# A change to a kernel

A Trainium2 kernel in raw Bass. Each change is traced through the code before it is run; then its result is given, and at the end why.

## The inputs

From the reference program:

~~~python
kernel_name = 'mk_audio_tower_d1_tok_audfeat1024_r4_4cb25a'
~~~

The reference program's inputs, by name, type and shape:

~~~text
x: float32 [32, 375, 256]
L0_tok_Wv: float32 [256, 256]
L0_tok_bv: float32 [256]
L0_tok_Wo: float32 [256, 256]
L0_tok_bo: float32 [256]
L0_tok_decay_w: float32 [32]
L0_attn_wq: float32 [256, 256]
L0_attn_bq: float32 [256]
L0_attn_wk: float32 [256, 256]
L0_attn_bk: float32 [256]
L0_attn_wv: float32 [256, 256]
L0_attn_bv: float32 [256]
L0_attn_wo: float32 [256, 256]
L0_attn_bo: float32 [256]
L0_ffn_router_w: float32 [256, 16]
L0_ffn_wg_r: float32 [16, 256, 64]
L0_ffn_wu_r: float32 [16, 256, 64]
L0_ffn_wd_r: float32 [16, 64, 256]
L0_ffn_wg_s: float32 [2, 256, 128]
L0_ffn_wu_s: float32 [2, 256, 128]
L0_ffn_wd_s: float32 [2, 128, 256]
~~~

## The kernel

This version passes the check below. Parts that the changes do not touch are left out, as marked.

~~~python
from contextlib import ExitStack
import concourse.bass as bass
from concourse import mybir
F32 = mybir.dt.float32
F32R = mybir.dt.float32r
BF16 = mybir.dt.bfloat16
U32 = mybir.dt.uint32
ALU = mybir.AluOpType
ACT = mybir.ActivationFunctionType
AX = mybir.AxisListType
P = 128
BANK = 512
# ... lines 13 to 16 left out
        self.B, self.S_in, self.D = x.shape
        self.TAPS = decay_w.shape[0]
        self.S = self.S_in + 1
# ... lines 20 to 22 left out
        self.NT = -(-self.S // P)
        self.T = [min(P, self.S - P * t) for t in range(self.NT)]
# ... lines 25 to 27 left out
        self.NS = wg_s.shape[0]
        self.RC = self.E * self.MR // P
        assert (self.D, self.NT, self.KC, self.HD, self.TAPS) == (256, 3, 2, 16, 32)
        assert self.E * self.MR == 8 * P and self.NS == 2 and wg_s.shape[2] == P
def wait_alone(eng, semaphore, value, passed):
    eng.wait_ge(semaphore, value)
    eng.sem_inc(passed, 1)
def attention_phase(nc, sem, sh, h2_dram, x, tok_Wv, tok_bv, tok_Wo, tok_bo, decay_w,
                    wq, bq, wk, bk, wv, bv, wo, bo):
    S, D, NT, T, B = sh.S, sh.D, sh.NT, sh.T, sh.B
# ... lines 38 to 43 left out
    with ExitStack() as ctx:
        def sb(name, shape, dt=F32):
            return ctx.enter_context(nc.sbuf_tensor(name, shape, dt))
        bank = [ctx.enter_context(nc.psum_tensor(f"bank{i}", [P, BANK], F32)) for i in range(8)]
# ... lines 48 to 56 left out
        w_mix = [sb(f"w_mix_{s}", [P, 2, D], F32R) for s in ("hi", "lo")]
        w_q = [sb(f"w_q_{s}", [P, 2, D], F32R) for s in ("hi", "lo")]
        w_k = [sb(f"w_k_{s}", [P, 2, D], F32R) for s in ("hi", "lo")]
        w_v = [sb(f"w_v_{s}", [P, 2, D], F32R) for s in ("hi", "lo")]
# ... lines 61 to 67 left out
        mixed = [sb(f"mixed_{s}", [P, 2, S], F32R) for s in ("hi", "lo")]
# ... lines 69 to 76 left out
        nT = [[sb(f"normedT{p}_{s}", [P, 2, S], F32R) for s in ("hi", "lo")] for p in range(2)]
        q_flat = [sb(f"q_flat_{s}", [P, 2, S], F32R) for s in ("hi", "lo")]
        k_flat = [sb(f"k_flat_{s}", [P, 2, S], F32R) for s in ("hi", "lo")]
# ... lines 80 to 83 left out
        maxT = [sb(f"maxT_{s}", [8, 2, S], F32R) for s in ("hi", "lo")]
# ... lines 85 to 88 left out
        passed_dve, passed_pool, passed_sp = (sem(f"passed_{e}") for e in ("dve", "pool", "sp"))
# ... lines 90 to 130 left out
        with nc.Block() as block:
# ... lines 132 to 143 left out
            def _(eng):
                def load(dst, src):
                    eng.dma_start(dst, src).then_inc(s_load, 16)
# ... lines 147 to 211 left out
            def _(eng):
                chain = [0]
                def link(ins):
                    chain[0] += 1
                    ins.then_inc(v_chain, 1)
# ... lines 217 to 227 left out
                for n, scale in (("wq", sh.HD ** -0.5), ("wk", 1.0)):
                    for e in range(2):
                        for h in range(2):
                            for k in range(2):
                                dst = perm[n][:, k, 128 * e + 64 * h:128 * e + 64 * h + 64]
                                src = raw[n][:, k, 128 * h:128 * h + 128].rearrange("p (j e f) -> p j e f", j=4, e=2)
# ... lines 234 to 251 left out
        LOOP_FROM, LOOPS = 1, (B - 6) // 2
        DENSE = 16
        class Step:
            def __init__(self, b, i, first_dense):
                self.b, self.i, self.first = b, i, first_dense
                self.real = b + 2 * i if isinstance(i, int) else b
                self.mix = 0 <= self.real + 3 < B
                self.front = 0 <= self.real + 2 < B
                self.maxima = 0 <= self.real + 1 < B
                self.attend = 0 <= self.real < B
                self.finish = 0 <= self.real - 1 < B
                names = self.names(self.real)
                self.dense = {n: first_dense + k for k, n in enumerate(names)}
                self.after = first_dense + len(names)
            @staticmethod
            def names(b):
                mix, front, maxima, attend, finish = (0 <= b + d < B for d in (3, 2, 1, 0, -1))
                return (["hid0", "hid1"] * front + ["maxT1"] * attend + ["nT0", "nT1"] * front
                        + ["out0", "out1"] * finish + ["q0", "q1", "k0", "k1"] * front
                        + ["val0", "maxT0", "val1"] * maxima + ["conv0", "conv1"] * mix)
            def at(self, stage_shift, per, c):
                return (self.b + stage_shift) * per + c + self.i * (2 * per)
            def turn(self, stage_shift, per=1, c=0):
                n = self.b + stage_shift
                return (n // 2) * per + c + self.i * per
            def product(self, name):
                k = self.dense[name]
                return k % 2, k + self.i * (2 * DENSE)
            def read_before(self, name):
                names = self.names(self.real - 1)
                return self.first - len(names) + names.index(name) + 1 + self.i * (2 * DENSE)
        def run_steps(eng, step_fn):
            at = 0
            for b in range(FIRST, LOOP_FROM):
                s = Step(b, 0, at)
                step_fn(s)
                at = s.after
            with eng.Fori(0, LOOPS) as i:
                for b in (LOOP_FROM, LOOP_FROM + 1):
                    s = Step(b, i, at)
                    assert s.after - at == DENSE
                    step_fn(s)
                    at = s.after
            for b in range(LOOP_FROM + 2, LAST - 2 * (LOOPS - 1) + 1):
                s = Step(b, LOOPS - 1, at)
                step_fn(s)
                at = s.after
        assert LOOP_FROM + 2 * LOOPS + 2 < B
# ... lines 300 to 302 left out
        with nc.Block() as block:
            @block.tensor
            def _(eng):
# ... lines 306 to 310 left out
                def close(ins):
                    ins.then_inc(dense_done, 1)
# ... lines 313 to 324 left out
                def conv(st, j):
                    if j == 0:
                        eng.wait_ge(x_loaded[(st.b + 1) % 2], st.turn(3, 32, 32))
                    ps = open_bank(st, f"conv{j}")
                    xs = x_in[(st.b + 1) % 2]
                    for t in range(NT):
                        n = min(BAND, S - t * P)
                        kk = sh.T_in[t]
                        last = eng.matmul(ps[:, t * P:t * P + n], xs[0:kk, t, j * P:(j + 1) * P],
# ... lines 334 to 336 left out
                def by_token(st, name, tiles, lhs, rhs):
                    ps = open_bank(st, name)
                    for n, t in enumerate(tiles):
                        tok = slice(t * P, t * P + T[t])
                        last = split_rows(ps, ps[0:T[t], n * D:(n + 1) * D],
                                          [([lhs[0][:, k, tok], lhs[1][:, k, tok]],
# ... lines 343 to 348 left out
                def normed_T(st, j):
                    ps = open_bank(st, f"nT{j}")
                    if j == 0:
                        eng.wait_ge(normed_done, st.at(2, NT, NT))
                    for t in range(NT):
                        last = eng.transpose(ps[:, t * P:t * P + T[t]], normed[0:T[t], t, j * P:(j + 1) * P],
                                             ident[0:T[t], 0:T[t]])
                    close(last)
                def query_key(st, name, j, w):
                    ps = open_bank(st, f"{name}{j}")
# ... lines 359 to 361 left out
                    src = nT[st.b % 2]
                    close(split_product(ps[:, 0:S], [([w[0][:, k, j * P:(j + 1) * P], w[1][:, k, j * P:(j + 1) * P]],
                                                      [src[0][:, k, :], src[1][:, k, :]]) for k in range(2)]))
                def values(st, n):
                    by_token(st, f"val{n}", [(0, 1), (2,)][n], nT[(st.b + 1) % 2], w_v)
                def out_rows_(st, n):
                    if n == 0:
                        eng.wait_ge(attn_done, st.at(-1, 2, 2))
                    ps = open_bank(st, f"out{n}")
                    for m, t in enumerate([(0, 1), (2,)][n]):
                        for k in range(2):
                            last = eng.matmul(ps[0:T[t], m * D:(m + 1) * D], attnT[:, k, t * P:t * P + T[t]],
# ... lines 374 to 376 left out
                def max_T(st, half, shift):
                    ps = open_bank(st, f"maxT{half}")
                    eng.wait_ge(max_taken, st.at(shift, GROUPS * UNITS, 2 * UNITS * (half + 1)))
                    for t in range(NT):
                        last = eng.transpose(ps[0:8, t * P:t * P + T[t]], neg_max[0:T[t], t, half, :],
                                             ident[0:T[t], 0:T[t]])
                    close(last)
                def scores_for_max(st, g, u):
                    n = g * UNITS + u
                    par = n % 2
                    if u == 0 and g % 2 == 0:
                        eng.wait_ge(rows_loaded[(st.b + 1) % 2][g // 2], st.turn(1, 192, 192))
                    if not (st.b + 1 == 0 and isinstance(st.i, int) and n < 2):
                        eng.wait_ge(max_taken, st.at(1, GROUPS * UNITS, n - 1))
                    ps = bank_max[par]
# ... lines 392 to 395 left out
                    for m, j in enumerate(heads):
                        slot = 4 * (g // 2) + j
                        eng.matmul(ps[0:T[t], m * w:(m + 1) * w],
# ... lines 399 to 402 left out
                    dst = ps[0:d, 0:len(heads) * w].rearrange("q (m w) -> q m w", w=w)[:, :, t * P:t * P + d]
                    eng.matmul(dst, ident_bf[0:d, 0:d], causal[0:d, 0:len(heads), 0:d], start=False, stop=True,
                               skip_group_check=True).then_inc(max_scores, 1)
                def scores_for_exp(st, g, u):
                    n = g * UNITS + u
                    par = n % 2
                    if u == 0 and g % 2 == 0:
                        eng.wait_ge(max_loaded[st.b % 2][g // 2], st.turn(0, 64, 64))
                    if not (st.b == 0 and isinstance(st.i, int) and n < 2):
                        eng.wait_ge(exp_done, st.at(0, GROUPS * UNITS, n - 1))
                    ps = bank_exp[par]
# ... lines 414 to 417 left out
                    for m, j in enumerate(heads):
                        slot = 4 * (g // 2) + j
                        last = eng.matmul(ps[0:T[t], m * w:(m + 1) * w],
# ... lines 421 to 424 left out
                def products_with_values(st, g, shift, t):
                    par = (st.b + shift) % 2
# ... lines 427 to 429 left out
                    if e == 0 and t == 0 and not (st.b == 0 and isinstance(st.i, int) and g == 0):
                        eng.wait_ge(attn_done, st.at(shift, 2, g // 2))
                    eng.wait_ge(probs_masked, st.at(shift, GROUPS * NT, g * NT + t + 1))
# ... lines 433 to 443 left out
                def step(st):
                    for n in range(GROUPS * UNITS):
# ... lines 446 to 454 left out
                        if 2 <= u < 2 + NT:
                            if g == 0 and st.finish:
# ... lines 457 to 461 left out
                        if st.finish and n in (8, 9):
# ... lines 463 to 475 left out
            def _(eng):
                def take_hi(st, name, dst, rows=P, bias=None):
                    par, k = st.product(name)
                    eng.wait_ge(dense_done, k + 1)
                    src = bank_dense[par][0:rows, 0:S]
                    if bias is None:
                        ins = eng.activation(dst, src, ACT.Copy)
                    else:
                        ins = eng.activation(dst, src, ACT.Identity, bias=bias)
                    ins.then_inc(dense_hi, 1)
                def exps(st, g, u):
                    n = g * UNITS + u
                    if u == 0 and not (isinstance(st.i, int) and st.b == 0 and g < 2):
# ... lines 489 to 496 left out
                def step(st):
                    for n in range(GROUPS * UNITS):
# ... lines 499 to 505 left out
                        if st.front and n in (11, 12):
                            if n == 11:
                                if not (isinstance(st.i, int) and st.b == -2):
                                    for h in range(2):
                                        eng.wait_ge(rows_loaded[(st.b + 1) % 2][h], st.turn(1, 192, 192))
# ... lines 511 to 519 left out
            def _(eng):
                HI = ["maxT1", "nT0", "nT1", "q0", "q1", "k0", "k1", "maxT0", "conv0", "conv1"]
                def take_lo(st, name, dst, hi, rows=P, bias=None):
                    par, k = st.product(name)
                    eng.wait_ge(dense_hi, st.hi_at + [m for m in HI if m in st.dense].index(name) + 1)
                    src = bank_dense[par][0:rows, 0:S]
                    if bias is None:
                        ins = eng.tensor_tensor(dst, src, hi.bitcast(F32), ALU.subtract)
                    else:
                        ins = eng.scalar_tensor_tensor(out=dst, in0=src, scalar=bias, in1=hi.bitcast(F32),
                                                       op0=ALU.add, op1=ALU.subtract)
                    ins.then_inc(dense_read, 1)
                def maxima(st, g, u):
# ... lines 533 to 537 left out
                    src = bank_max[n % 2][0:T[t], 0:len(heads) * w].rearrange("q (m w) -> q m w", w=w)
                    first = 4 * e + heads[0]
                    dst = neg_max[0:T[t], t, hf, first:first + len(heads)]
                    eng.tensor_reduce(dst, src, AX.X, ALU.max, negate=True).then_inc(max_taken, 1)
                def hid_out(st, n):
                    par, k = st.product(f"hid{n}")
                    if n == 0 and not (isinstance(st.i, int) and st.b < 0):
                        eng.wait_ge(resid_done, st.at(0, NT, NT))
                    eng.wait_ge(dense_done, k + 1)
                    for m, t in enumerate([(0, 1), (2,)][n]):
                        last = eng.tensor_tensor(hid[st.b % 2][0:T[t], t, :], bank_dense[par][0:T[t], m * D:(m + 1) * D],
                                                 bias_mix[0:T[t], :], ALU.add)
# ... lines 550 to 558 left out
                def values(st, n):
                    par, k = st.product(f"val{n}")
                    eng.wait_ge(dense_done, k + 1)
                    for m, t in enumerate([(0, 1), (2,)][n]):
                        dst = val[(st.b + 1) % 2][0:T[t], t, :, :].rearrange("k a (q f) -> k a q f", q=4)[:, :, 0::3, :]
                        src = bank_dense[par][0:T[t], m * D:(m + 1) * D].rearrange("k (a e f) -> k a e f", e=2, f=16)
                        b = bias_v[0:T[t], :].rearrange("k (a e f) -> k a e f", e=2, f=16)
                        last = eng.tensor_tensor(dst, src, b, ALU.add)
                    last.then_inc(dense_read, 1)
                def out_sum(st, n):
                    if n == 0:
                        eng.wait_ge(resid_done, st.at(-1, NT, NT))
                        if not (isinstance(st.i, int) and st.b - 1 < 2):
                            eng.wait_ge(stored[(st.b - 1) % 2], st.turn(-3, 32, 32))
                    par, k = st.product(f"out{n}")
                    eng.wait_ge(dense_done, k + 1)
                    for m, t in enumerate([(0, 1), (2,)][n]):
                        last = eng.tensor_tensor(out_rows[(st.b - 1) % 2][0:T[t], t, :],
                                          bank_dense[par][0:T[t], m * D:(m + 1) * D],
                                          resid[(st.b - 1) % 2][0:T[t], t, :], ALU.add)
                    last.then_inc(dense_read, 1)
                def normalise(st, half, shift, piece):
                    if piece == 0:
                        eng.wait_ge(pv_done, st.at(shift, GROUPS, 2 * half + 2))
                    cols = slice(piece * (S // 2), (piece + 1) * (S // 2))
                    eng.reciprocal(recip[:, cols], bank_sum[:, cols]).then_inc(s_recip, 1)
                    if piece == 1:
                        eng.wait_ge(s_recip, st.at(shift, 4, 2 * half + 2))
                        eng.tensor_tensor(attnT[:, half, :], bank_attn[:, 0:S], recip[:, :], ALU.mult)\
                            .then_inc(attn_done, 1)
                def step(st):
                    for n in range(GROUPS * UNITS):
# ... lines 591 to 599 left out
                        if n in (5, 6) and st.finish:
# ... lines 601 to 604 left out
                        if st.finish and n in (9, 10):
# ... lines 606 to 629 left out
            def _(eng):
# ... lines 631 to 637 left out
                def norm(st):
                    wait_alone(eng, moments_done, st.at(2, NT, NT), passed_pool)
                    for t in range(NT):
                        eng.tensor_scalar(var_eps[0:T[t], t:t + 1], moments[0:T[t], t, 1:2], EPS, None,
                                          ALU.add).then_inc(s_pool, 1)
                    eng.wait_ge(s_pool, st.at(2, 2 * NT, NT))
                    for t in range(NT):
                        eng.tensor_tensor(rstd[0:T[t], t:t + 1], var_eps[0:T[t], t:t + 1],
                                          minus_half[0:T[t], t:t + 1], ALU.pow).then_inc(s_pool, 1)
                    wait_alone(eng, s_pool, st.at(2, 2 * NT, 2 * NT), passed_pool)
                    for t in range(NT):
                        eng.tensor_scalar(normed[0:T[t], t, :], hid[st.b % 2][0:T[t], t, :],
                                          moments[0:T[t], t, 0:1], rstd[0:T[t], t:t + 1],
                                          ALU.subtract, ALU.mult).then_inc(normed_done, 1)
                def residual(st):
                    par = (st.b + 1) % 2
                    eng.wait_ge(dense_read, st.read_before("hid1"))
                    if st.finish:
                        _, k = st.product("out1")
                        eng.wait_ge(dense_read, k + 1)
                    for t in range(NT):
                        eng.tensor_tensor(resid[par][0:T[t], t, :], hid[par][0:T[t], t, :],
                                          bias_o[0:T[t], :], ALU.add).then_inc(resid_done, 1)
                def step(st):
                    if st.front:
                        norm(st)
# ... lines 664 to 671 left out
            def _(eng):
                def load_x(st):
                    for shift in (3, 4, 5) if st.b == FIRST else (5,):
                        if isinstance(st.i, int) and st.b + shift + 2 * st.i >= B:
                            continue
                        par = (st.b + shift) % 2
                        if shift == 5:
                            _, k = st.product("conv1")
                            wait_alone(eng, dense_done, k + 1, passed_sp)
                        n = st.b + shift + 2 * st.i
# ... lines 682 to 684 left out
                        eng.dma_start(x_in[par][0:sh.T_in[-1], NT - 1, :], x[n, full:, :])\
                            .then_inc(x_loaded[par], 16)
                def rows(st, half):
                    par = st.b % 2
                    if half == 0:
                        _, k = st.product("k1")
                        wait_alone(eng, dense_read, k + 1, passed_sp)
# ... lines 692 to 700 left out
                def max_rows(st, half, shift):
                    par = (st.b + shift) % 2
# ... lines 703 to 709 left out
                def store(st):
# ... lines 711 to 714 left out
                    wait_alone(eng, dense_read, k + 1, passed_sp)
# ... lines 716 to 718 left out
                def step(st):
                    if st.attend:
                        max_rows(st, 1, 0)
                    if st.finish:
                        store(st)
                    if st.front:
                        rows(st, 0)
                    if st.maxima:
                        max_rows(st, 0, 1)
                    if st.mix:
                        load_x(st)
                    if st.front:
                        rows(st, 1)
                run_steps(eng, step)
                for par in range(2):
                    eng.wait_ge(stored[par], 32 * (B // 2))
def expert_phase(nc, sem, sh, h2_dram, out, router_w, wg_r, wu_r, wd_r, wg_s, wu_s, wd_s):
# ... lines 736 to 742 stand in the diff
        def sb(name, shape, dt=F32):
            return ctx.enter_context(nc.sbuf_tensor(name, shape, dt))
        bank = [ctx.enter_context(nc.psum_tensor(f"ebank{i}", [P, BANK], F32)) for i in range(8)]
        bank_gate, bank_up, bank_y, bank_prep = bank[0:2], bank[2:4], bank[4:6], bank[6:8]
        ident = sb("e_ident", [P, P])
        minus_half = sb("e_minus_half", [P, NT])
        expert_no = sb("expert_no", [P, NT, E])
        w_gate = [sb(f"w_gate_{s}", [P, 2, C, P], F32R) for s in ("hi", "lo")]
        w_up = [sb(f"w_up_{s}", [P, 2, C, P], F32R) for s in ("hi", "lo")]
        w_down = [sb(f"w_down_{s}", [P, C, D], F32R) for s in ("hi", "lo")]
        w_router = [sb(f"w_router_{s}", [P, 2, E], F32R) for s in ("hi", "lo")]
        raw_gate = sb("raw_gate", [P, 2, C, P])
        raw_up = sb("raw_up", [P, 2, C, P])
        raw_down = sb("raw_down", [P, C, D])
        raw_router = sb("raw_router", [P, 2, E])
        h2 = [sb(f"h2_{p}", [P, NT, D]) for p in range(2)]
        y_rows = [sb(f"y_rows{p}", [P, NT, D]) for p in range(2)]
        normed = sb("e_normed", [P, NT, D])
# ... lines 761 to 764 left out
        nT = [[sb(f"e_normedT{p}_{s}", [P, 2, S], F32R) for s in ("hi", "lo")] for p in range(2)]
# ... lines 766 to 778 left out
        comb_all = [sb(f"comb_all{p}", [P, RC, S]) for p in range(2)]
        tanh = [sb(f"tanh{p}", [P, S]) for p in range(2)]
        gated = [sb(f"gated{p}", [P, S]) for p in range(2)]
        hidden = [sb(f"hidden{p}", [P, S]) for p in range(2)]
        weighted = [sb(f"weighted{p}", [P, S]) for p in range(2)]
        hid_hi = [sb(f"hid_hi{p}", [P, S], F32R) for p in range(RING)]
        hid_lo = [sb(f"hid_lo{p}", [P, S], F32R) for p in range(RING)]
        comb_dram = [nc.dram_tensor(f"comb_dram{p}", [E, S], F32, kind="Internal").ap() for p in range(2)]
        w_loaded = sem("w_loaded")
        passed_dve, passed_pool, passed_sp = (sem(f"e_passed_{e}") for e in ("dve", "pool", "sp"))
# ... lines 789 to 791 left out
        h2_loaded = [sem(f"h2_loaded{p}") for p in range(2)]
        comb_stored = [sem(f"comb_stored{p}") for p in range(2)]
        comb_loaded = [sem(f"comb_loaded{p}") for p in range(2)]
        y_stored = [sem(f"y_stored{p}") for p in range(2)]
# ... lines 796 to 798 left out
        e_normed_done = sem("e_normed_done")
# ... lines 800 to 802 left out
        route = sem("route")
        route_exp = sem("route_exp")
        gate_done = sem("gate_done")
        up_done = sem("up_done")
        tanh_done = sem("tanh_done")
        gated_done = sem("gated_done")
        hidden_done = sem("hidden_done")
        weighted_done = sem("weighted_done")
# ... lines 811 to 817 stand in the diff
            def _(eng):
                def load(dst, src):
                    eng.dma_start(dst, src).then_inc(w_loaded, 16)
                for raw_, routed, shared in ((raw_gate, wg_r, wg_s), (raw_up, wu_r, wu_s)):
                    for k in range(2):
                        for e2 in range(2):
                            load(raw_[:, k, 0:RC, sh.MR * e2:sh.MR * (e2 + 1)],
                                 routed.rearrange("(c e) (k p) m -> e k p c m", e=2, k=2)[e2, k])
                        load(raw_[:, k, RC:C, :], shared.rearrange("n (k p) m -> k p n m", k=2)[k])
                load(raw_down[:, 0:RC, :], wd_r.rearrange("(c e) m d -> (e m) c d", e=2))
                load(raw_down[:, RC:C, :], wd_s.rearrange("n m d -> m n d"))
                load(raw_router[:, :, :], router_w.rearrange("(k p) e -> p k e", k=2))
# ... lines 830 to 840 left out
            def _(eng):
                eng.wait_ge(w_loaded, 16 * 15)
                n = 0
                for full, (hi, lo) in ((raw_gate, w_gate), (raw_up, w_up), (raw_down, w_down),
                                       (raw_router, w_router)):
                    n += 1
                    if len(full.shape) == 4:
                        full, hi, lo = (a[:, :, :, :] for a in (full, hi, lo))
                    else:
                        full, hi, lo = (a[:, :, :] for a in (full, hi, lo))
                    eng.tensor_copy(hi, full).then_inc(w_chain, 1)
                    eng.wait_ge(w_chain, n)
                    eng.tensor_tensor(lo, full, hi.bitcast(F32), ALU.subtract)
        LOOPS = (B - 2) // 2
        class Step:
            def __init__(self, n, i):
# ... lines 857 to 864 stand in the diff
                return ((self.n + shift) // 2) * per + c + self.i * per
            def early(self, n):
                return isinstance(self.i, int) and self.i == 0 and self.n < n
        def run_steps(eng, step_fn):
# ... lines 869 to 884 stand in the diff
                def split3(out, pairs, first):
                    terms = [(a[i], m[j]) for a, m in pairs for i, j in ((0, 0), (0, 1), (1, 0))]
                    for n, (a, m) in enumerate(terms):
                        last = eng.matmul(out, a, m, start=(first and n == 0), stop=(n == len(terms) - 1),
                                          skip_group_check=True)
                    return last
                def open_prep(st, c):
                    if not (st.n == -1 and c < 2):
                        eng.wait_ge(prep_read, st.at(1, 4, c - 1))
                def normed_T(st):
                    for j in range(2):
                        open_prep(st, j)
                        if j == 0:
                            eng.wait_ge(e_normed_done, st.at(1, NT, NT))
# ... lines 899 to 902 left out
                def router(st):
                    eng.wait_ge(prep_read, st.at(1, 4, 2))
                    src = nT[(st.n + 1) % 2]
                    for t in range(NT):
                        tok = slice(t * P, t * P + T[t])
                        last = split3(bank_prep[0][0:T[t], t * E:(t + 1) * E],
                                      [([src[0][:, k, tok], src[1][:, k, tok]],
# ... lines 910 to 912 left out
                    open_prep(st, 3)
                    eng.wait_ge(route, st.at(1, ROUTE, ROUTE))
                    for t in range(NT):
                        last = eng.transpose(bank_prep[1][0:E, t * P:t * P + T[t]], comb[0:T[t], t, :],
                                             ident[0:T[t], 0:T[t]])
                    last.then_inc(prep_done, 1)
                def gate_up(st, c):
                    src = nT[st.n % 2]
# ... lines 921 to 952 stand in the diff
            def _(eng):
                def tanh_of(st, c):
                    if not (st.early(1) and c < 2):
                        eng.wait_ge(gated_done, st.at(0, C, c - 1))
# ... lines 957 to 990 stand in the diff
                        .then_inc(gated_done, 1)
                    eng.wait_ge(up_done, st.at(0, C, c + 1))
                    eng.wait_ge(gated_done, st.at(0, C, c + 1))
                    eng.scalar_tensor_tensor(out=hidden[c % 2][:, :], in0=gated[c % 2][:, :], scalar=0.5,
                                             in1=bank_up[c % 2][:, 0:S], op0=ALU.mult, op1=ALU.mult)\
                        .then_inc(hidden_done, 1)
                def norm_stats(st):
                    par = (st.n + 1) % 2
                    eng.wait_ge(h2_loaded[par], st.turn(1, 32, 32))
                    for t in range(NT):
                        eng.bn_stats(stats[0:T[t], t, :], h2[par][0:T[t], t, :]).then_inc(e_stats_done, 1)
# ... lines 1002 to 1004 left out
                def routing(st, part):
                    count = [0]
                    def link(ins):
                        ins.then_inc(route, 1)
                        count[0] += 1
                        wait_alone(eng, route, st.at(1, ROUTE, part[1] + count[0]), passed_dve)
                    if part[0] == 0:
                        eng.wait_ge(prep_done, st.at(1, 4, 3))
                        eng.tensor_copy(logits[:, 0:NT - 1, :],
                                        bank_prep[0][:, 0:(NT - 1) * E].rearrange("p (t e) -> p t e", e=E))
                        eng.tensor_copy(logits[0:T[-1], NT - 1, :], bank_prep[0][0:T[-1], (NT - 1) * E:NT * E])\
                            .then_inc(prep_read, 1)
                        wait_alone(eng, prep_read, st.at(1, 4, 3), passed_dve)
                        for t in range(NT):
                            ins = eng.max(top[:, t, :], logits[:, t, :])
                        link(ins)
                        for t in range(NT):
                            ins = eng.max_index(top_no[:, t, :], top[:, t, :], logits[:, t, :])
                        link(ins)
                        link(eng.tensor_copy(top_nof[:, :, :], top_no[:, :, 0:2]))
                        link(eng.tensor_tensor(shifted[:, :, :], logits[:, :, :],
                                               top[:, :, 0:1].broadcast_to([P, NT, E]), ALU.subtract))
                        link(eng.tensor_tensor(chosen[:, :, :], expert_no[:, :, :],
                                               top_nof[:, :, 0:1].broadcast_to([P, NT, E]), ALU.is_equal))
                        link(eng.tensor_tensor(chosen2[:, :, :], expert_no[:, :, :],
                                               top_nof[:, :, 1:2].broadcast_to([P, NT, E]), ALU.is_equal))
                        link(eng.tensor_tensor(chosen[:, :, :], chosen[:, :, :], chosen2[:, :, :], ALU.add))
                    else:
                        eng.wait_ge(route_exp, st.at(1, 1, 1))
                        link(eng.tensor_reduce(all_sum[:, :], exps[:, :, :], AX.X, ALU.add))
                        link(eng.tensor_tensor(chosen[:, :, :], chosen[:, :, :], exps[:, :, :], ALU.mult))
                        link(eng.tensor_reduce(top_sum[:, :], chosen[:, :, :], AX.X, ALU.add))
                        link(eng.scalar_tensor_tensor(out=top_sum[:, :], in0=all_sum[:, :], scalar=1e-9,
                                                      in1=top_sum[:, :], op0=ALU.mult, op1=ALU.add))
                        link(eng.reciprocal(inv_sum[:, :], top_sum[:, :]))
# ... lines 1040 to 1078 stand in the diff
                def norm(st):
                    wait_alone(eng, e_moments_done, st.at(1, NT, NT), passed_pool)
                    for t in range(NT):
                        eng.tensor_scalar(var_eps[0:T[t], t:t + 1], moments[0:T[t], t, 1:2], EPS, None,
                                          ALU.add).then_inc(e_pool, 1)
                    eng.wait_ge(e_pool, st.at(1, 2 * NT, NT))
                    for t in range(NT):
                        eng.tensor_tensor(rstd[0:T[t], t:t + 1], var_eps[0:T[t], t:t + 1],
                                          minus_half[0:T[t], t:t + 1], ALU.pow).then_inc(e_pool, 1)
                    wait_alone(eng, e_pool, st.at(1, 2 * NT, 2 * NT), passed_pool)
                    for t in range(NT):
                        eng.tensor_scalar(normed[0:T[t], t, :], h2[(st.n + 1) % 2][0:T[t], t, :],
# ... lines 1091 to 1118 stand in the diff
                def load_h2(par, n):
                    eng.dma_start(h2[par][:, 0:NT - 1, :],
                                  h2_dram[n, 0:FULL, :].rearrange("(t p) d -> p t d", p=P)).then_inc(h2_loaded[par], 16)
                    eng.dma_start(h2[par][0:T[-1], NT - 1, :], h2_dram[n, FULL:, :]).then_inc(h2_loaded[par], 16)
                def step(st):
# ... lines 1124 to 1149 stand in the diff
def audio_tower(nc, x, tok_Wv, tok_bv, tok_Wo, tok_bo, decay_w, wq, bq, wk, bk, wv, bv, wo, bo,
                router_w, wg_r, wu_r, wd_r, wg_s, wu_s, wd_s, out):
    sh = Shapes(x, decay_w, wg_r, wg_s)
    h2_dram = nc.dram_tensor("h2_dram", [sh.B, sh.S, sh.D], F32, kind="Internal").ap()
    with ExitStack() as ctx:
        def sem(name):
            return ctx.enter_context(nc.semaphore(name))
        attention_phase(nc, sem, sh, h2_dram, x, tok_Wv, tok_bv, tok_Wo, tok_bo, decay_w,
                        wq, bq, wk, bk, wv, bv, wo, bo)
        expert_phase(nc, sem, sh, h2_dram, out, router_w, wg_r, wu_r, wd_r, wg_s, wu_s, wd_s)
# ... lines 1160 to 1178 left out
~~~

## The check

Each version is built for the chip and then run in the instruction-level simulator with its race detector on. The run must end, and the outputs must be finite and agree with the reference within bounds. A version can fail by a data race, a semaphore race, a deadlock, NaN or inf, wrong values, a read of memory that it has not written, or a refusal by the build. The simulator fills memory that was never written with NaN and refuses most reads of bytes that still belong to an earlier tile. The race detector takes semaphore waits and drains, with what follows from them, as order. Queue order serves between TensorE's matmuls and transposes, except in the row-tile case below; on another engine it does not order a compute instruction's write after an earlier compute instruction's read, whatever the distance. It also counts as data races, when nothing orders them, two engines on one PSUM bank and 32-partition quadrant, reads included; two matmuls from different row tiles of one tiling mode into one bank and quadrant; and two Pool instructions in which different Q7 cores both read or both write the same 16 partitions, the cores being counted from each operand's start partition. A wait on an engine's compute instruction covers its earlier compute instructions. Most reads of SBUF or PSUM bytes last written under another tensor's name are refused, padding included.

## Change 1, to the kernel above

~~~diff
--- before.py
+++ after.py
@@ -736,7 +736,7 @@
     S, D, NT, T, B, E = sh.S, sh.D, sh.NT, sh.T, sh.B, sh.E
     RC = sh.RC
     C = RC + sh.NS
-    RING = 2
+    RING = 4
     TILES = [(0, 1), (2,)]
     FULL = P * (NT - 1)
     with ExitStack() as ctx:
@@ -811,7 +811,7 @@
         hi_done = sem("hi_done")
         lo_done = sem("lo_done")
         down_done = sem("down_done")
-        y_done = sem("y_done")
+        h2_kept = sem("h2_kept")
         y_read = sem("y_read")
         with nc.Block() as block:
             @block.sync
@@ -857,8 +857,9 @@
                 self.n, self.i = n, i
                 real = n + 2 * i if isinstance(i, int) else n
                 self.prep = real + 1 < B
-                self.experts = real >= 0
-                self.load = isinstance(i, int) is False or real + 2 < B
+                self.experts = 0 <= real < B
+                self.finish = real >= 1 or not isinstance(i, int)
+                self.load = not isinstance(i, int) or real + 3 < B
             def at(self, shift, per, c):
                 return (self.n + shift) * per + c + self.i * (2 * per)
             def turn(self, shift, per, c=0):
@@ -869,16 +870,18 @@
             step_fn(Step(-1, 0))
             step_fn(Step(0, 0))
             step_fn(Step(1, 0))
-            with eng.Fori(1, LOOPS) as i:
+            with eng.Fori(1, LOOPS - 1) as i:
                 step_fn(Step(0, i))
                 step_fn(Step(1, i))
-            step_fn(Step(0, LOOPS))
-            step_fn(Step(1, LOOPS))
+            for i in (LOOPS - 1, LOOPS):
+                step_fn(Step(0, i))
+                step_fn(Step(1, i))
+            step_fn(Step(2, LOOPS))
         ROUTE = 13
-        def ring_hi(st, c):
-            return hid_hi[c % RING]
-        def ring_lo(st, c):
-            return hid_lo[c % RING]
+        def weights_of(c):
+            return RC + c if c < sh.NS else c - sh.NS
+        def ring(parts, n, c):
+            return parts[(n * C + c) % RING]
         with nc.Block() as block:
             @block.tensor
             def _(eng):
@@ -921,32 +924,36 @@
                     if not (st.early(1) and c < 2):
                         eng.wait_ge(hidden_done, st.at(0, C, c - 1))
                     for w, ps, done in ((w_gate, bank_gate, gate_done), (w_up, bank_up, up_done)):
-                        split3(ps[c % 2][:, 0:S], [([w[0][:, k, c, :], w[1][:, k, c, :]],
+                        split3(ps[c % 2][:, 0:S], [([w[0][:, k, weights_of(c), :], w[1][:, k, weights_of(c), :]],
                                                     [src[0][:, k, :], src[1][:, k, :]]) for k in range(2)],
                                True).then_inc(done, 1)
-                def down(st, c):
+                def down(st, shift, c):
                     if c == 0 and not st.early(1):
                         eng.wait_ge(y_read, st.at(0, 1, 0))
-                    eng.wait_ge(lo_done, st.at(0, C, c + 1))
+                    eng.wait_ge(lo_done, st.at(shift, C, c + 1))
+                    hi, lo = ring(hid_hi, st.n + shift, c), ring(hid_lo, st.n + shift, c)
                     for b, tiles in enumerate(TILES):
                         for m, t in enumerate(tiles):
                             tok = slice(t * P, t * P + T[t])
                             last = split3(bank_y[b][0:T[t], m * D:(m + 1) * D],
-                                          [([ring_hi(st, c)[:, tok], ring_lo(st, c)[:, tok]],
-                                            [w_down[0][:, c, :], w_down[1][:, c, :]])], c == 0 and m == 0)
+                                          [([hi[:, tok], lo[:, tok]],
+                                            [w_down[0][:, weights_of(c), :], w_down[1][:, weights_of(c), :]])],
+                                          c == 0 and m == 0)
                     last.then_inc(down_done, 1)
                 def step(st):
-                    for c in range(C + 2):
-                        if st.experts and c < C:
+                    for c in range(C):
+                        if st.experts:
                             gate_up(st, c)
-                        if st.experts and c >= 2:
-                            down(st, c - 2)
+                        if c >= 2 and st.experts:
+                            down(st, 0, c - 2)
+                        if c < 2 and st.finish:
+                            down(st, -1, C - 2 + c)
                         if st.prep:
-                            if c == 4:
+                            if c == 3:
                                 normed_T(st)
-                            if c == 6:
+                            if c == 5:
                                 router(st)
-                            if c == 9:
+                            if c == 8:
                                 comb_T(st)
                 run_steps(eng, step)
             @block.scalar
@@ -957,34 +964,50 @@
                     eng.wait_ge(gate_done, st.at(0, C, c + 1))
                     eng.activation(tanh[c % 2][:, :], bank_gate[c % 2][:, 0:S], ACT.Tanh, scale=0.5)\
                         .then_inc(tanh_done, 1)
-                def hi_of(st, c):
-                    if not (st.early(1) and c < 2):
-                        eng.wait_ge(down_done, st.at(0, C, c - 1))
-                    eng.wait_ge(weighted_done, st.at(0, C, c + 1))
-                    eng.activation(ring_hi(st, c)[:, :], weighted[c % 2][:, :], ACT.Copy).then_inc(hi_done, 1)
+                def hi_of(st, shift, c):
+                    if not (st.early(1) and c < RING):
+                        eng.wait_ge(down_done, st.at(shift, C, c + 1 - RING))
+                    if c < sh.NS:
+                        eng.wait_ge(hidden_done, st.at(shift, C, c + 1))
+                        src = hidden[c % 2]
+                    else:
+                        eng.wait_ge(weighted_done, st.at(shift, RC, c - sh.NS + 1))
+                        src = weighted[c % 2]
+                    eng.activation(ring(hid_hi, st.n + shift, c)[:, :], src[:, :], ACT.Copy).then_inc(hi_done, 1)
+                def keep_h2(st):
+                    par = (st.n + 1) % 2
+                    eng.wait_ge(h2_loaded[par], st.turn(1, 32, 32))
+                    if not st.early(1):
+                        eng.wait_ge(y_stored[par], st.turn(-1, 32, 32))
+                    eng.activation(y_rows[par][:, 0:NT - 1, :], h2[par][:, 0:NT - 1, :], ACT.Copy)
+                    eng.activation(y_rows[par][0:T[-1], NT - 1, :], h2[par][0:T[-1], NT - 1, :], ACT.Copy)\
+                        .then_inc(h2_kept, 1)
                 def step(st):
-                    for c in range(C + 1):
-                        if st.experts and c < C:
+                    for c in range(C):
+                        if st.experts:
                             tanh_of(st, c)
-                        if st.experts and c >= 1:
-                            hi_of(st, c - 1)
+                        if c == 0 and st.finish:
+                            hi_of(st, -1, C - 1)
+                        if c >= 1 and st.experts:
+                            hi_of(st, 0, c - 1)
                         if st.prep:
-                            if c == 4:
+                            if c == 3:
                                 for j in range(2):
                                     eng.wait_ge(prep_done, st.at(1, 4, j + 1))
                                     eng.activation(nT[(st.n + 1) % 2][0][:, j, :], bank_prep[j][:, 0:S], ACT.Copy)\
                                         .then_inc(nT_hi_done, 1)
-                            if c == 7:
+                            if c == 5:
+                                keep_h2(st)
+                            if c == 6:
                                 eng.wait_ge(route, st.at(1, ROUTE, 4))
                                 eng.activation(exps[:, :, :], shifted[:, :, :], ACT.Exp).then_inc(route_exp, 1)
                 run_steps(eng, step)
             @block.vector
             def _(eng):
                 def gate_times_up(st, c):
-                    if c < 2 and st.early(1):
-                        pass
-                    else:
-                        eng.wait_ge(weighted_done, st.at(0, C, c - 1))
+                    k = c - 2 if c >= 2 else C - 2 + c
+                    if k >= sh.NS and not (st.early(1) and c < 2):
+                        eng.wait_ge(weighted_done, st.at(0 if c >= 2 else -1, RC, k - sh.NS + 1))
                     eng.wait_ge(tanh_done, st.at(0, C, c + 1))
                     eng.scalar_tensor_tensor(out=gated[c % 2][:, :], in0=tanh[c % 2][:, :], scalar=1.0,
                                              in1=bank_gate[c % 2][:, 0:S], op0=ALU.add, op1=ALU.mult)\
@@ -1040,39 +1063,48 @@
                         link(eng.tensor_tensor(comb[:, :, :], chosen[:, :, :],
                                                inv_sum[:, :].rearrange("p (t a) -> p t a", a=1)
                                                .broadcast_to([P, NT, E]), ALU.mult))
+                def lo_of(st, shift, c):
+                    eng.wait_ge(hi_done, st.at(shift, C, c + 1))
+                    src = hidden[c % 2] if c < sh.NS else weighted[c % 2]
+                    eng.tensor_tensor(ring(hid_lo, st.n + shift, c)[:, :], src[:, :],
+                                      ring(hid_hi, st.n + shift, c)[:, :].bitcast(F32), ALU.subtract)\
+                        .then_inc(lo_done, 1)
                 def result(st):
-                    if not st.early(2):
-                        eng.wait_ge(y_stored[st.n % 2], st.turn(-2, 32, 32))
-                    eng.wait_ge(down_done, st.at(0, C, C))
+                    eng.wait_ge(h2_kept, st.at(-1, 1, 1))
+                    eng.wait_ge(down_done, st.at(-1, C, C))
+                    rows = y_rows[(st.n - 1) % 2]
                     for b, tiles in enumerate(TILES):
                         for m, t in enumerate(tiles):
-                            ins = eng.tensor_tensor(y_rows[st.n % 2][0:T[t], t, :],
-                                                    bank_y[b][0:T[t], m * D:(m + 1) * D],
-                                                    h2[st.n % 2][0:T[t], t, :], ALU.add)
+                            ins = eng.tensor_tensor(rows[0:T[t], t, :], bank_y[b][0:T[t], m * D:(m + 1) * D],
+                                                    rows[0:T[t], t, :], ALU.add)
                     ins.then_inc(y_read, 1)
                 def step(st):
                     for c in range(C):
                         if st.experts:
                             gate_times_up(st, c)
+                        if c == 0 and st.finish:
+                            lo_of(st, -1, C - 1)
+                        if c >= 1 and st.experts:
+                            lo_of(st, 0, c - 1)
+                        if c == 1 and st.finish:
+                            result(st)
                         if st.prep:
-                            if c == 2:
+                            if c == 0:
                                 norm_stats(st)
-                            if c == 4:
+                            if c == 3:
                                 for j in range(2):
                                     eng.wait_ge(nT_hi_done, st.at(1, 2, j + 1))
                                     dst = nT[(st.n + 1) % 2]
                                     eng.tensor_tensor(dst[1][:, j, :], bank_prep[j][:, 0:S],
                                                       dst[0][:, j, :].bitcast(F32), ALU.subtract)\
                                         .then_inc(prep_read, 1)
-                            if c == 6:
+                            if c == 5:
                                 routing(st, (0, 0))
+                            if c == 7:
+                                routing(st, (1, 7))
                             if c == 8:
-                                routing(st, (1, 7))
-                            if c == 9:
                                 eng.wait_ge(prep_done, st.at(1, 4, 4))
                                 eng.tensor_copy(combT[:, :], bank_prep[1][0:E, 0:S]).then_inc(prep_read, 1)
-                    if st.experts:
-                        result(st)
                 run_steps(eng, step)
             @block.gpsimd
             def _(eng):
@@ -1091,28 +1123,18 @@
                                           moments[0:T[t], t, 0:1], rstd[0:T[t], t:t + 1],
                                           ALU.subtract, ALU.mult).then_inc(e_normed_done, 1)
                 def weigh(st, c):
-                    if not (st.early(1) and c < 2):
-                        eng.wait_ge(lo_done, st.at(0, C, c - 1))
+                    eng.wait_ge(lo_done, st.at(0, C, c - 1))
                     wait_alone(eng, hidden_done, st.at(0, C, c + 1), passed_pool)
-                    if c == 0:
+                    if c == sh.NS:
                         eng.wait_ge(comb_loaded[st.n % 2], st.turn(0, 32, 32))
-                    if c < RC:
-                        eng.tensor_tensor(weighted[c % 2][:, :], hidden[c % 2][:, :],
-                                          comb_all[st.n % 2][:, c, :], ALU.mult).then_inc(weighted_done, 1)
-                    else:
-                        eng.tensor_copy(weighted[c % 2][:, :], hidden[c % 2][:, :]).then_inc(weighted_done, 1)
-                def lo_of(st, c):
-                    eng.wait_ge(hi_done, st.at(0, C, c + 1))
-                    eng.tensor_tensor(ring_lo(st, c)[:, :], weighted[c % 2][:, :],
-                                      ring_hi(st, c)[:, :].bitcast(F32), ALU.subtract).then_inc(lo_done, 1)
+                    eng.tensor_tensor(weighted[c % 2][:, :], hidden[c % 2][:, :],
+                                      comb_all[st.n % 2][:, c - sh.NS, :], ALU.mult).then_inc(weighted_done, 1)
                 def step(st):
-                    for c in range(C + 1):
-                        if st.experts and c < C:
+                    if st.prep:
+                        norm(st)
+                    if st.experts:
+                        for c in range(sh.NS, C):
                             weigh(st, c)
-                        if st.experts and c >= 1:
-                            lo_of(st, c - 1)
-                        if st.prep and c == 2:
-                            norm(st)
                 run_steps(eng, step)
             @block.sync
             def _(eng):
@@ -1124,26 +1146,29 @@
                     if st.n == -1:
                         load_h2(0, 0)
                         load_h2(1, 1)
+                    if st.finish:
+                        n = st.n - 1 + 2 * st.i
+                        rows = y_rows[(st.n - 1) % 2]
+                        wait_alone(eng, y_read, st.at(-1, 1, 1), passed_sp)
+                        eng.dma_start(out[n, 0:FULL, :].rearrange("(t p) d -> p t d", p=P),
+                                      rows[:, 0:NT - 1, :]).then_inc(y_stored[(st.n - 1) % 2], 16)
+                        eng.dma_start(out[n, FULL:, :], rows[0:T[-1], NT - 1, :])\
+                            .then_inc(y_stored[(st.n - 1) % 2], 16)
                     if st.prep:
                         par = (st.n + 1) % 2
+                        if st.load:
+                            wait_alone(eng, h2_kept, st.at(1, 1, 1), passed_sp)
+                            wait_alone(eng, e_normed_done, st.at(1, NT, NT), passed_sp)
+                            load_h2(par, st.n + 3 + 2 * st.i)
                         eng.wait_ge(prep_read, st.at(1, 4, 4))
                         eng.dma_start(comb_dram[par], combT[:, :]).then_inc(comb_stored[par], 16)
                         wait_alone(eng, comb_stored[par], st.turn(1, 16, 16), passed_sp)
-                        if st.n >= 1 or not isinstance(st.i, int) or st.i > 0:
-                            eng.wait_ge(weighted_done, st.at(-1, C, C))
+                        if not st.early(1):
+                            eng.wait_ge(weighted_done, st.at(-1, RC, RC))
                         for e2 in range(2):
                             eng.dma_start(comb_all[par][64 * e2:64 * e2 + 64, :, :],
                                           bass.AP(comb_dram[par].tensor, e2 * S, [[0, 64], [2 * S, RC], [1, S]]))\
                                 .then_inc(comb_loaded[par], 16)
-                    if st.experts:
-                        n = st.n + 2 * st.i
-                        wait_alone(eng, y_read, st.at(0, 1, 1), passed_sp)
-                        eng.dma_start(out[n, 0:FULL, :].rearrange("(t p) d -> p t d", p=P),
-                                      y_rows[st.n % 2][:, 0:NT - 1, :]).then_inc(y_stored[st.n % 2], 16)
-                        eng.dma_start(out[n, FULL:, :], y_rows[st.n % 2][0:T[-1], NT - 1, :])\
-                            .then_inc(y_stored[st.n % 2], 16)
-                        if st.load:
-                            load_h2(st.n % 2, n + 2)
                 run_steps(eng, step)
                 for par in range(2):
                     eng.wait_ge(y_stored[par], 32 * (B // 2))
~~~

### Trace

1. The hunks, in order.
- RING 2→4: `hid_hi`, `hid_lo`.
- Semaphore `y_done` becomes `h2_kept`.
- Step: `experts`, new `finish`, `load` now `real + 3 < B`.
- run_steps: `Fori(1, LOOPS - 1)`, two unrolled pairs, then Step(2, LOOPS).
- `weights_of` and `ring`: chunks 0,1 are the shared experts, 2..9 the routed ones.
- TensorE: `down(st, shift, c)`; the last two chunks run in the next step; prep at c=3,5,8.
- ScalarE: `hi_of` with shift, new `keep_h2` from `h2` to `y_rows`.
- VectorE: new wait in `gate_times_up`, `lo_of` moved here, `result` one step late and in place.
- Pool: `norm` first, `weigh` only for c=2..9.
- Sync: store of sample n-1 first, then load of n+3, then comb.

2. Loop trips. RC = 8, NS = 2, so C = 10. For even B, LOOPS = (B-2)/2. The register loop covers i = 1..LOOPS-2, then LOOPS-1 and LOOPS are unrolled. Step(2, LOOPS) has real = B: `experts` and `prep` are false and `finish` is true, so sample B-1 ends there. Loads: 0 and 1 at first, then real = -1..B-4 loads 2..B-1, each once. In the loop the largest load is 4+2(LOOPS-2) = B-2, in bounds. B is 32, the first dimension of `x`; the final `32 * (B // 2)` fits an even B.

3. Ring slots. `(n * C + c) % RING`: 2·i·10 = 20i is a multiple of 4, so dropping i is harmless; n=-1, c=9 gives 3, as 10+9 does. Chunk g overwrites g-4, whose down must be done: `down_done >= 10n + c + 1 - 4`. At n=0, c<4 it is skipped, with nothing earlier; at n=1, c=0 it is 7, chunks 0..6. `lo_of` needs the same for `hid_lo` and gets it through `hi_done`. Growth is 4·4·S, at most 6 KiB; the printed large tensors leave room.

4. Can `hidden[c % 2]` be overwritten early? At c=2, k=0, so no `weighted_done` wait remains. Readers of hidden 0 are `hi_of` on ScalarE and `lo_of(0)` on VectorE. `lo_of(0)` waited `hi_done >= 10n+1`, which settles ScalarE. For VectorE's own read, `eng.wait_ge(gated_done, st.at(0, C, c + 1))` stands before the hidden write, and gated(2) is queued after `lo_of(0)`; a wait on it covers the earlier read. At c=4, k=2 waits `weighted_done >= 8n+1`, Pool's read. At c=0, k=8 gives at(-1, 8, 7), chunk 8 of the former sample.

5. Does `gated` lose its order at c=2,3? Gated(c) must follow hidden(c-2)'s read. `gate_up(c)` waits `hidden_done >= 10n+c-1`; then `gate_done`, `tanh_done`, and VectorE's `tanh_done` wait carry it.

6. `weighted`. `weigh(c)` waits `lo_done >= 10n+c-1`. For c=2 that is lo(0) of this sample, later than lo(8) of the previous one, the last reader of `weighted[0]`; `hi_of` came before that lo. First trip n=0 wants 1, which lo(0) supplies without Pool, since `hi_of` takes c<2 from `hidden`.

7. Is there a cycle between engines? Step n: TensorE gate_up(0), then down(-1,8), whose lo(8) was issued at VectorE's c=9 of step n-1. ScalarE tanh(0), hi(-1,9), with weighted(9) from Pool's previous step. VectorE gate(0), lo(-1,9), norm_stats. TensorE gate_up(1), down(-1,9). VectorE gate(1), lo(0), `result`. TensorE gate_up(2), then down(0,0) waits `y_read >= n`, which is the result just made. Pool's `norm` needs only VectorE c=0. Then c=3 transposes and nT; c=5 router after `prep_read` 2; VectorE's `routing` gives 7 links; ScalarE exp at c=6 waits 4 of them; VectorE c=7 gives 6 more, 13 in all; TensorE c=8 `comb_T`, VectorE c=8 copy. In each case the gate work of that c precedes the prep wait. No cycle appears.

8. `h2_kept`. Keep of sample n+1 is in step n, so step -1 gives 1. `result` in step n waits at(-1,1,1) = n, the keep of sample n-1. Sync's load in step n waits at(1,1,1) = n+2, the keep of n+1. VectorE's bn_stats read of the same `h2` ends before Pool's moments wait, and Pool's read before `e_normed_done`, which Sync also awaits. Sample n+3 has the parity of n+1. Waits on `h2_loaded` by VectorE and ScalarE both precede those increments, so the added reader makes no semaphore race.

9. `y_rows`. In step 1 `keep_h2` writes `y_rows[0]` for sample 2 after `y_stored[0] >= turn(-1) = 32`, sample 0's two DMAs. For n=0, i=1: (-1)//2·32+32+32 = 32 on parity 1, sample 1. Sync stores n-1 at the head of step n, from `y_read` at VectorE c=1, before ScalarE's c=5: no block. Only the second activation increments, which covers the first. `result` reads exactly rows 0:T[t], all written by the keep. In place with one PSUM input is legal by the PSUM page of the Trainium skill, which allows VectorE one tensor input from PSUM.

10. `bank_y` accumulation. The start flag falls at c==0, m==0, now the shared chunk, issued after `y_read`. The Trainium skill's PSUM page says a clearing matmul clears the whole bank over its quadrants and the next one onto clear bits overwrites, so m=1 begins correctly. Ten chunks follow, the last two in the next step; `gate_up` between them uses other banks.

11. Prep buffers under the earlier places. `moments`, `normed`, `nT`: VectorE's wait on `nT_hi_done` in step n-1 follows TensorE's transposes and Pool's norm, so the writes of step n are ordered. nT of n+1 overwrites that of n-1 after `prep_done`, queued behind its gate_up matmuls. Lines 1002-1004 are left out.

12. `combT` and comb. The copy at c=8 of step n must follow the DMA of step n-1: that DMA's `comb_stored`, then `comb_loaded`, then weigh(2), hi(2), VectorE's lo(2) at c=3. `comb_all[par]` is rewritten after `weighted_done` at(-1,8,8); skipped for n=-1,0, where no reader exists. Pool now waits `comb_loaded` at c==NS, its first weigh. `comb_dram` reuse follows through the same chain.

13. Operands and values. `weights_of` pairs shared c=0,1 with 8,9 and routed c with c-2; `comb_all` uses c-2 likewise. `lo_of` on VectorE writes F32R as `take_lo` does. The removed `y_done` has no printed use.

14. Forecast: no fault was found. The riskiest new access is `keep_h2` writing `y_rows`, closed by `eng.wait_ge(y_stored[par], st.turn(-1, 32, 32))`; next the hidden overwrite at c=2, closed by the `gated_done` wait. The version should pass.

Verdict before the run: it passes the check (chance of passing: 88 in 100).

### Result

The version passed the check.

## Why change 1 passed

A near version deadlocked:

~~~text
DeadlockException: Deadlock detected!
simulate(): machine quiescent with 7 timeline(s) still parked — deadlock:
  Core 0: ACT waits for PE, PE waits for DVE, DVE waits for ACT.
  The program has branches, so an instruction said to be still to come may never run.
  Core 0: ACT is stuck at I-9132 (Activation, kernel.py:965): gate_done (Sem166) is 23 and must be >= 24. PE I-7340 (Matmult, kernel.py:891) adds 1 on each pass of its loop, and PE is stuck in that loop at I-7378; 59 more instructions would add to it.
[cut]
~~~

From that version to this one:

~~~diff
--- before.py
+++ after.py
@@ -859,5 +859,5 @@
                 self.prep = real + 1 < B
                 self.experts = 0 <= real < B
-                self.finish = real >= 1
+                self.finish = real >= 1 or not isinstance(i, int)
                 self.load = not isinstance(i, int) or real + 3 < B
             def at(self, shift, per, c):
~~~

The fragile line is `self.finish = real >= 1 or not isinstance(i, int)`. Inside `Fori` the index is a register, so `real` is just `n`, 0 or 1. With `real >= 1` alone, every looped `Step(0, i)` counts as having nothing to finish, although it must close sample 2i-1. The second clause makes `finish` true there. The deciding rule comes from the code: a flag fixed while the loop body is built must hold on every trip.

The near version's message fits at sample 2. `gate_done` 23 means that three of its gates are done, and `tanh_of` at c=3 needs 24. TensorE, after `gate_up(st, 2)`, reaches `down(st, 0, 0)`, where `eng.wait_ge(y_read, st.at(0, 1, 0))` wants 2. Only sample 0's `result` has run, since sample 1's was dropped, so `y_read` is 1. VectorE is likely at `lo_of(st, 0, 1)`, which wants `hi_done` 22. The dropped `hi_of(st, -1, C - 1)` leaves the count one short, at 21, until ScalarE goes on. That is the printed ring of ACT, PE and DVE; the two latter waits are not named by the message. Here all the carried-over calls run, and the counts agree.

On a chip. No chip run of this version is shown, and a pass in the simulator leaves that open.

The trace in hindsight. The forecast was right. Step 7 decided it: it reaches "which is the result just made", the `y_read` link that the near version lost. It took `finish` as true in looped steps without testing it; step 2 evaluates it only at the last step, and step 14 names `keep_h2` as riskiest instead. Step 10 is false in "Ten chunks follow": after chunk 0 nine follow, ten in all. Step 7's "needs only VectorE c=0" for Pool leans on left-out moment lines. The pass settles the doubts on deadlock, `hidden`, `gated` and `y_rows` for the simulator.

To carry over. When work is carried into the next step of a loop with a register index, evaluate each build-time guard with that index, and check that the looped step issues every carried-over increment its absolute waits count.
